# A change to a kernel

A Trainium2 kernel in raw Bass. Each change is traced through the code before it is run; then its result is given, and at the end why.

## The inputs

From the reference program:

~~~python
kernel_name = 'mk_rec_standalone_d1_rec_c916c6'
_drawn_inputs = setup_inputs
def setup_inputs(seed: int = 0):
    np.random.seed(seed)
    _w = jnp.asarray
    def _rec_inputs():
        import jax
        import jax.numpy as jnp
        _rk = jax.random.key(seed)
        r_embedded_features = -0.000611745 + 1.00059 * jax.random.normal(jax.random.fold_in(_rk, 1), (1024, 39, 16), jnp.float32)
        return r_embedded_features
    r_embedded_features = _rec_inputs()
    def _L0_rec_setup():
        import jax, jax.numpy as jnp
        import numpy as np
        B, F0, D = (4096, 39, 16)
        CIN = [128, 128, 128]
        def _cin_layer(X0, Xi, W, b):
            H = W.shape[0]
            F0_, Fi = (X0.shape[1], Xi.shape[1])
            Wr = W.reshape(H, F0_, Fi)
            return jnp.einsum('hjk,bjd,bkd->bhd', Wr, X0, Xi) + b[None, :, None]
        key = jax.random.key(seed)
        ks = jax.random.split(key, 4)
        x = jax.random.normal(ks[0], (B, F0, D), dtype=jnp.float32)
        fields = [F0] + CIN
        inp = {'embedded_features': x}
        for i in range(len(CIN)):
            cin = F0 * fields[i]
            cout = fields[i + 1]
            kw = jax.random.fold_in(ks[1], i)
            inp[f'W{i}'] = jax.random.normal(kw, (cout, cin), dtype=jnp.float32) / np.sqrt(cin)
            inp[f'b{i}'] = jnp.zeros((cout,), dtype=jnp.float32)
        return inp
    _L0_rec_all = _L0_rec_setup()
    _L0_rec_in = {k: v for k, v in _L0_rec_all.items() if k in ('W0', 'b0', 'W1', 'b1', 'W2', 'b2', )}
    del _L0_rec_all
    return {
        "r_embedded_features": r_embedded_features,
        "L0_rec_W0": _L0_rec_in["W0"],
        "L0_rec_b0": _L0_rec_in["b0"],
        "L0_rec_W1": _L0_rec_in["W1"],
        "L0_rec_b1": _L0_rec_in["b1"],
        "L0_rec_W2": _L0_rec_in["W2"],
        "L0_rec_b2": _L0_rec_in["b2"],
    }
def setup_inputs(seed=0):
    import zlib
    import numpy as np
    out = dict(_drawn_inputs(seed))
    spreads = {'L0_rec_b0': (0.0, 0.1), 'L0_rec_b1': (0.0, 0.1), 'L0_rec_b2': (0.0, 0.1)}
    factors = {}
    for name, (base, spread) in spreads.items():
        noise = np.random.default_rng([zlib.crc32(name.encode()), seed]).standard_normal(out[name].shape)
        drawn = base * np.exp(spread * noise) if base else spread * noise
        out[name] = jnp.asarray(drawn.astype(out[name].dtype))
    for name, factor in factors.items():
        out[name] = (out[name] * factor).astype(out[name].dtype)
    return out
~~~

## The kernel

This version passes the check below.

~~~python
from contextlib import ExitStack
import concourse.bass as bass
import numpy as np
from concourse import mybir
P = 128
BATCH, FIELDS, EMB = 1024, 39, 16
HID = 128
COLS = BATCH * EMB
TILE_B = P // EMB
STEP = 512
TILES = STEP // P
NSTEPS = COLS // STEP
PER_TRIP = 4
TRIPS = NSTEPS // PER_TRIP
TRIP_TILES = PER_TRIP * TILES
TRIP_B = TRIP_TILES * TILE_B
COPIES = P // FIELDS
ROWS = COPIES * FIELDS
SHIFTS = (FIELDS + 1) // 2
GROUPS = -(-SHIFTS // COPIES)
CJ = 4
CHUNKS = -(-FIELDS // CJ)
JX = FIELDS + 1
ACT_CHUNKS = tuple(range(0, CHUNKS, 2))
DVE_CHUNKS = tuple(range(1, CHUNKS, 2))
NA = len(ACT_CHUNKS)
ND = sum(min(CJ, FIELDS - CJ * c) for c in DVE_CHUNKS)
BANKS = 4
FORM_AT = [4 * g for g in range(GROUPS)]
ROUND_AT = [r + 1 for r in FORM_AT]
LOW_AT = [r + 2 for r in FORM_AT]
SUM_AT = [r + 6 for r in FORM_AT]
X1_AT = SUM_AT[-1] + 2
SPLIT_AT, PAIR_AT, SAVE_AT = 6, 2, 4
R_FROM, R_CHUNKS = CHUNKS + 6, 6
F32 = mybir.dt.float32
F32R = mybir.dt.float32r
ALU = mybir.AluOpType
ACT = mybir.ActivationFunctionType
AX_X = mybir.AxisListType.X
def fields_of(c):
    return slice(CJ * c, min(CJ * c + CJ, FIELDS))
def own_chunk(chunks, at):
    return min(t * CHUNKS + c for t in range(TILES) for c in chunks if t * CHUNKS + c >= at)
def act_through(tile, c):
    return NA * (tile + 1) + ACT_CHUNKS.index(c) + 1
def dve_through(tile, c):
    return ND * (tile + 1) + sum(fields_of(k).stop - fields_of(k).start for k in DVE_CHUNKS if k <= c)
def cin_kernel(nc, x_twice, x_rep, x_row, w0a, w0b, w1, w2, b0, b1, b2, out):
    with ExitStack() as ctx:
        def sb(name, shape, dt=F32):
            return ctx.enter_context(nc.sbuf_tensor(name, shape, dt))
        def psum(name, shape):
            return ctx.enter_context(nc.psum_tensor(name, shape, F32))
        def sem(name):
            return ctx.enter_context(nc.semaphore(name))
        y = [psum(f"y{b}", [P, CJ, HID]) for b in range(BANKS)]
        z = psum("z", [ROWS, STEP])
        x1_ps = psum("x1_ps", [P, STEP])
        pair_ps = psum("pair_ps", [P, TILE_B, JX])
        r_ps = psum("r_ps", [P, TRIP_B])
        w0_a = sb("w0_a", [ROWS, GROUPS, HID])
        w0_b = sb("w0_b", [ROWS, GROUPS, HID])
        w0_h = sb("w0_h", [ROWS, GROUPS, HID], F32R)
        w0_l = sb("w0_l", [ROWS, GROUPS, HID], F32R)
        w1_h = sb("w1_h", [P, FIELDS, HID], F32R)
        w1_l = sb("w1_l", [P, FIELDS, HID], F32R)
        w2_s = sb("w2_s", [P, FIELDS, HID])
        b0_s = sb("b0_s", [P, 1])
        b0_16 = sb("b0_16", [P, 1])
        b1_row = sb("b1_row", [P, HID])
        b2_s = sb("b2_s", [P, 1])
        b2_16 = sb("b2_16", [P, 1])
        xs = [sb(f"xs{p}", [ROWS, GROUPS, STEP]) for p in range(2)]
        xr = [sb(f"xr{p}", [ROWS, STEP]) for p in range(2)]
        xn = [sb(f"xn{p}", [P, TILES, JX]) for p in range(2)]
        xn_h = [sb(f"xn_h{p}", [P, TILES, JX], F32R) for p in range(2)]
        xn_l = [sb(f"xn_l{p}", [P, TILES, JX], F32R) for p in range(2)]
        diag_h = [sb(f"diag_h{p}", [P, TILES, TILE_B, JX], F32R) for p in range(2)]
        diag_l = [sb(f"diag_l{p}", [P, TILES, TILE_B, JX], F32R) for p in range(2)]
        x1_h = [sb(f"x1_h{p}", [P, STEP], F32R) for p in range(2)]
        x1_l = [sb(f"x1_l{p}", [P, STEP], F32R) for p in range(2)]
        z_h = [sb(f"z_h{p}", [ROWS, STEP], F32R) for p in range(2)]
        z_l = [sb(f"z_l{p}", [ROWS, STEP], F32R) for p in range(2)]
        acc_d = [sb(f"acc_d{p}", [P, 2, HID]) for p in range(2)]
        acc_a = [sb(f"acc_a{p}", [P, CJ, HID]) for p in range(2)]
        prod = [sb(f"prod{p}", [P, CJ, HID]) for p in range(NA - 1)]
        x2 = [sb(f"x2_{p}", [P, HID]) for p in range(2)]
        x2_h = [sb(f"x2_h{p}", [P, HID], F32R) for p in range(2)]
        x2_l = [sb(f"x2_l{p}", [P, HID], F32R) for p in range(2)]
        pair = sb("pair", [P, JX, TRIP_B])
        w1_f = pair[:, 0:FIELDS, :]
        out0 = sb("out0", [P, BATCH + STEP // EMB])
        out1 = sb("out1", [P, TRIP_B + BATCH])
        out2 = sb("out2", [P, TRIP_B + BATCH])
        s_w0_in = sem("s_w0_in")
        s_consts = sem("s_consts")
        s_w1 = [sem(f"s_w1_{q}") for q in range(CHUNKS)]
        s_w2 = sem("s_w2")
        s_x = [sem(f"s_x{p}") for p in range(2)]
        s_xn = [sem(f"s_xn{p}") for p in range(2)]
        s_diag = [sem(f"s_diag{p}") for p in range(2)]
        s_clear = sem("s_clear")
        s_w0 = sem("s_w0")
        s_w0h = sem("s_w0h")
        s_w0l = sem("s_w0l")
        s_w1h = sem("s_w1h")
        s_w1l = sem("s_w1l")
        s_ones = sem("s_ones")
        s_z = sem("s_z")
        s_zh = sem("s_zh")
        s_zl = sem("s_zl")
        s_sum0 = sem("s_sum0")
        s_x1h = sem("s_x1h")
        s_x1l = sem("s_x1l")
        s_out0 = sem("s_out0")
        s_y = [sem(f"s_y{b}") for b in range(BANKS)]
        s_dve = sem("s_dve")
        s_act = sem("s_act")
        s_chain = sem("s_chain")
        s_x2 = sem("s_x2")
        s_x2h = sem("s_x2h")
        s_x2l = sem("s_x2l")
        s_xnh = sem("s_xnh")
        s_xnl = sem("s_xnl")
        s_pair = sem("s_pair")
        s_pair_sb = sem("s_pair_sb")
        s_r = sem("s_r")
        s_out1 = sem("s_out1")
        s_out2 = sem("s_out2")
        s_last = sem("s_last")
        s_store = sem("s_store")
        block = ctx.enter_context(nc.Block())
        z_first = [z[:, :], y[0][0:ROWS, :, :].rearrange("p j h -> p (j h)")]
        LOW_AFTER = 2
        CHAIN = NA + 1
        XCOLS = x_twice.shape[1]
        X_LOADS, DIAG_LOADS = 16 * (COPIES + 1), 16 * 2 * TILE_B
        def filled(i, q):
            return PER_TRIP * TILES * CHUNKS // BANKS * i + q // BANKS + 1
        @block.sync
        def _(sp):
            def load_x(g, par):
                cols = bass.ds(g * STEP, STEP)
                for c in range(COPIES):
                    rows = x_twice[c:c + FIELDS, cols]
                    src = bass.AP(tensor=rows.tensor, offset=rows.offset,
                                  ap=[[XCOLS, FIELDS], [COPIES * XCOLS, GROUPS], [1, STEP]])
                    sp.dma_start(xs[par][c * FIELDS:(c + 1) * FIELDS, :, :], src).then_inc(s_x[par], 16)
                sp.dma_start(xr[par][:, :], x_rep[:, cols]).then_inc(s_x[par], 16)
            def load_xn(g, par):
                sp.dma_start(xn[par][:, :, :], x_row[bass.ds(g * P, P), :, :]).then_inc(s_xn[par], 16)
            def place_diag(g, par):
                sp.wait_ge(s_xnl, g + 1)
                for diag, parts in ((diag_h, xn_h), (diag_l, xn_l)):
                    for b in range(TILE_B):
                        rows = slice(b * EMB, (b + 1) * EMB)
                        sp.dma_start(diag[par][rows, :, b, :].bitcast(F32),
                                     parts[par][rows, :, :].bitcast(F32)).then_inc(s_diag[par], 16)
            for dst, src in ((w0_a, w0a), (w0_b, w0b)):
                sp.dma_start(dst[:, :, :].rearrange("p g m -> p (g m)"), src).then_inc(s_w0_in, 16)
            load_x(0, 0)
            sp.dma_start(b0_s[:, :], b0.rearrange("(h o) -> h o", o=1)).then_inc(s_consts, 16)
            sp.dma_start(b2_s[:, :], b2.rearrange("(h o) -> h o", o=1)).then_inc(s_consts, 16)
            sp.dma_start(b1_row[:, :], b1.rearrange("(o h) -> o h", o=1).to_broadcast([P, HID])).then_inc(s_consts, 16)
            load_xn(0, 0)
            w1_v = w1.rearrange("k (j h) -> k j h", h=HID)
            for q in range(CHUNKS):
                sp.dma_start(w1_f[:, fields_of(q), :], w1_v[:, fields_of(q), :]).then_inc(s_w1[q], 16)
            sp.dma_start(w2_s[:, :, :].rearrange("p j h -> p (j h)"), w2).then_inc(s_w2, 16)
            sp.wait_ge(s_clear, 4)
            place_diag(0, 0)
            with sp.Fori(0, TRIPS) as i:
                for a in range(PER_TRIP):
                    g, par = PER_TRIP * i + a + 1, (a + 1) % 2
                    sp.wait_ge(s_out0, g)
                    load_x(g, par)
                    sp.wait_ge(s_dve, TILES * ND * (g - 1) + ND)
                    sp.wait_ge(s_act, TILES * NA * (g - 1) + NA)
                    load_xn(g, par)
                    place_diag(g, par)
            sp.wait_ge(s_last, 1)
            sp.dma_start(out[0], out0[:, 0:BATCH]).then_inc(s_store, 16)
            sp.wait_ge(s_out1, TRIPS + 1)
            sp.dma_start(out[1], out1[:, TRIP_B:]).then_inc(s_store, 16)
            sp.wait_ge(s_out2, TRIPS + 2)
            sp.dma_start(out[2], out2[:, TRIP_B:]).then_inc(s_store, 16)
            sp.wait_ge(s_store, 48)
        @block.tensor
        def _(pe):
            def split_matmul(out_, w_h, w_l, m_h, m_l, start, stop):
                pe.matmul(out_, w_h, m_h, start=start, stop=False)
                pe.matmul(out_, w_h, m_l, start=False, stop=False)
                return pe.matmul(out_, w_l, m_h, start=False, stop=stop)
            def sum_products(g, odd, t):
                par = (odd + t) % 2
                pe.wait_ge(s_zl, GROUPS * g + t + 1)
                if t == 0:
                    pe.wait_ge(s_out0, g + 1)
                split_matmul(x1_ps[:, :], w0_h[:, t, :], w0_l[:, t, :], z_h[par][:, :], z_l[par][:, :],
                             t == 0, t == GROUPS - 1).then_inc(s_sum0, 1)
            def layer1(i, a, t, c):
                q = (a * TILES + t) * CHUNKS + c
                bank = q % BANKS
                tile, before = TRIP_TILES * i + (q - BANKS) // CHUNKS, (q - BANKS) % CHUNKS
                if before in ACT_CHUNKS:
                    pe.wait_ge(s_act, act_through(tile, before))
                else:
                    pe.wait_ge(s_dve, dve_through(tile, before))
                js, cols = fields_of(c), slice(t * P, t * P + P)
                split_matmul(y[bank][:, 0:js.stop - js.start, :], x1_h[a % 2][:, cols], x1_l[a % 2][:, cols],
                             w1_h[:, js, :], w1_l[:, js, :], True, True).then_inc(s_y[bank], 1)
            def pair_sums(tile, u):
                pe.wait_ge(s_x2l, tile + 3)
                pe.wait_ge(s_pair_sb, tile + 3)
                par, t = u // TILES % 2, u % TILES
                split_matmul(pair_ps[:, :, :], x2_h[u % 2][:, :], x2_l[u % 2][:, :],
                             diag_h[par][:, t, :, :], diag_l[par][:, t, :, :], True, True).then_inc(s_pair, 1)
            def layer2(i, js):
                if js.start == 0:
                    pe.wait_ge(s_pair_sb, TRIP_TILES * i + 3)
                    pe.wait_ge(s_out2, i + 1)
                for j in range(js.start, js.stop):
                    last = pe.matmul(r_ps[:, :], w2_s[:, j, :], pair[:, j, :],
                                     start=(j == 0), stop=(j == FIELDS - 1))
                if js.stop == FIELDS:
                    last.then_inc(s_r, 1)
            pe.wait_ge(s_w0h, 1)
            pe.wait_ge(s_w0l, 1)
            for t in range(GROUPS):
                sum_products(0, 0, t)
            pe.wait_ge(s_clear, 5)
            pe.wait_ge(s_w1h, CHUNKS)
            pe.wait_ge(s_w1l, CHUNKS)
            pe.wait_ge(s_w2, 16)
            with pe.Fori(0, TRIPS) as i:
                for a in range(PER_TRIP):
                    g = PER_TRIP * i + a + 1
                    pe.wait_ge(s_x1l, g)
                    for t in range(TILES):
                        u = a * TILES + t
                        for c in range(CHUNKS):
                            r = t * CHUNKS + c
                            if r in SUM_AT:
                                sum_products(g, a + 1, SUM_AT.index(r))
                            if c == PAIR_AT:
                                if t == 2:
                                    pe.wait_ge(s_diag[a % 2], DIAG_LOADS * (PER_TRIP // 2 * i + a // 2 + 1))
                                pair_sums(TRIP_TILES * i + u - 2, (u - 2) % TRIP_TILES)
                            n = u * CHUNKS + c - R_FROM
                            if 0 <= n < R_CHUNKS:
                                layer2(i, slice(n * FIELDS // R_CHUNKS, (n + 1) * FIELDS // R_CHUNKS))
                            layer1(i, a, t, c)
            pair_sums(TRIPS * TRIP_TILES - 2, TRIP_TILES - 2)
            pair_sums(TRIPS * TRIP_TILES - 1, TRIP_TILES - 1)
            layer2(TRIPS, slice(0, FIELDS))
        @block.scalar
        def _(act):
            def round_z(g, odd, t, z=z[:, :]):
                par = (odd + t) % 2
                act.wait_ge(s_z, GROUPS * g + t + 1)
                if not isinstance(g, int) or t > 1:
                    act.wait_ge(s_sum0, GROUPS * g + t - 1)
                act.activation(z_h[par][:, :], z, ACT.Copy).then_inc(s_zh, 1)
            def round_x1(g, par):
                act.wait_ge(s_sum0, GROUPS * g + GROUPS)
                act.activation(x1_h[par][:, :], x1_ps[:, :], ACT.Identity, bias=b0_s[:, 0:1]).then_inc(s_x1h, 1)
            def weigh(i, a, t, c):
                q = (a * TILES + t) * CHUNKS + c
                bank = q % BANKS
                tile = TRIP_TILES * i + a * TILES + t
                k = ACT_CHUNKS.index(c)
                if k == 0:
                    act.wait_ge(s_x2, tile + 1)
                    dst = acc_a[t % 2]
                else:
                    act.wait_ge(s_chain, CHAIN * tile + k)
                    dst = prod[k - 1]
                act.wait_ge(s_y[bank], filled(i, q))
                for s in range(CJ):
                    last = act.activation(dst[:, s, :], y[bank][:, s, :], ACT.Copy,
                                          scale=xn[a % 2][:, t, CJ * c + s:CJ * c + s + 1])
                last.then_inc(s_act, 1)
            def round_x2(tile, par):
                act.wait_ge(s_x2, tile + 3)
                act.activation(x2_h[par][:, :], x2[par][:, :], ACT.Copy).then_inc(s_x2h, 1)
            def round_xn(g, par, loads):
                act.wait_ge(s_xn[par], loads)
                act.activation(xn_h[par][:, :, :], xn[par][:, :, :], ACT.Copy).then_inc(s_xnh, 1)
            def save_pair(tile, u):
                act.wait_ge(s_pair, tile + 3)
                act.activation(pair[:, :, TILE_B * u:TILE_B * u + TILE_B],
                               pair_ps[:, :, :].rearrange("k b j -> k j b"), ACT.Copy).then_inc(s_pair_sb, 1)
            act.wait_ge(s_w0, 1)
            act.activation(w0_h[:, :, :], w0_a[:, :, :], ACT.Copy).then_inc(s_w0h, 1)
            act.activation(prod[-1][0:ROWS, 0, 0:2], w0_a[:, 0, 0:2], ACT.Copy).then_inc(s_act, NA)
            act.activation(prod[-1][0:ROWS, 1, 0:2], w0_a[:, 0, 0:2], ACT.Copy).then_inc(s_pair_sb, 1)
            act.wait_ge(s_consts, 3 * 16)
            for q in range(CHUNKS):
                if q < GROUPS:
                    round_z(0, 0, q, z_first[q % 2])
                if q == GROUPS:
                    round_x1(0, 0)
                act.wait_ge(s_w1[q], 16)
                act.activation(w1_h[:, fields_of(q), :], w1_f[:, fields_of(q), :], ACT.Copy).then_inc(s_w1h, 1)
            round_xn(0, 0, 16)
            act.wait_ge(s_w1l, CHUNKS)
            act.wait_ge(s_ones, 1)
            with act.Fori(0, TRIPS) as i:
                for a in range(PER_TRIP):
                    g = PER_TRIP * i + a + 1
                    act.wait_ge(s_xn[a % 2], 16 * (PER_TRIP // 2 * i + a // 2) + 16)
                    for t in range(TILES):
                        u = a * TILES + t
                        for c in ACT_CHUNKS:
                            r = t * CHUNKS + c
                            for k in range(GROUPS):
                                if r == own_chunk(ACT_CHUNKS, ROUND_AT[k]):
                                    round_z(g, a + 1, k)
                            if r == own_chunk(ACT_CHUNKS, X1_AT):
                                round_x1(g, (a + 1) % 2)
                            if c == SPLIT_AT:
                                round_x2(TRIP_TILES * i + u - 1, (u - 1) % 2)
                            if (t, c) == (2, 0):
                                round_xn(g, (a + 1) % 2, 16 * (PER_TRIP // 2 * i + (a + 1) // 2 + 1))
                            if c == SAVE_AT:
                                if u == 2:
                                    act.wait_ge(s_out1, i + 1)
                                save_pair(TRIP_TILES * i + u - 2, (u - 2) % TRIP_TILES)
                            weigh(i, a, t, c)
            round_x2(TRIPS * TRIP_TILES - 1, 1)
            save_pair(TRIPS * TRIP_TILES - 2, TRIP_TILES - 2)
            save_pair(TRIPS * TRIP_TILES - 1, TRIP_TILES - 1)
        @block.vector
        def _(dve):
            def form_z(g, par, t, z=z[:, :]):
                dve.tensor_tensor(z, xs[par][:, t, :], xr[par][:, :], ALU.mult).then_inc(s_z, 1)
            def low_z(g, odd, t, z=z[:, :]):
                par = (odd + t) % 2
                dve.wait_ge(s_zh, GROUPS * g + t + 1)
                dve.tensor_tensor(z_l[par][:, :], z, z_h[par][:, :].bitcast(F32),
                                  ALU.subtract).then_inc(s_zl, 1)
            def low_x1(g, par):
                dve.wait_ge(s_x1h, g + 1)
                dve.scalar_tensor_tensor(out=x1_l[par][:, :], in0=x1_ps[:, :], scalar=b0_s[:, 0:1],
                                         in1=x1_h[par][:, :].bitcast(F32), op0=ALU.add,
                                         op1=ALU.subtract).then_inc(s_x1l, 1)
                dve.tensor_reduce(out0[:, bass.ds(g * (STEP // EMB), STEP // EMB)],
                                  x1_ps[:, :].rearrange("h (b d) -> h b d", d=EMB), AX_X,
                                  ALU.add).then_inc(s_out0, 1)
            def low_xn(par):
                dve.tensor_tensor(xn_l[par][:, :, :], xn[par][:, :, :], xn_h[par][:, :, :].bitcast(F32),
                                  ALU.subtract).then_inc(s_xnl, 1)
            def weigh(i, a, t, c):
                q = (a * TILES + t) * CHUNKS + c
                bank = q % BANKS
                tile = TRIP_TILES * i + a * TILES + t
                done = dve_through(tile - 1, DVE_CHUNKS[-1])
                for s in range(fields_of(c).stop - fields_of(c).start):
                    x = xn[a % 2][:, t, CJ * c + s:CJ * c + s + 1]
                    f = CJ * DVE_CHUNKS.index(c) + s
                    acc = acc_d[t % 2][:, f % 2, :]
                    if f == 0:
                        dve.wait_ge(s_x2, tile + 1)
                    if s == 0:
                        dve.wait_ge(s_y[bank], filled(i, q))
                    if f > 1:
                        dve.wait_ge(s_dve, done + f - 1)
                    if f == 1:
                        step = dve.tensor_scalar(acc, y[bank][:, s, :], x, None, ALU.mult)
                    else:
                        step = dve.scalar_tensor_tensor(out=acc, in0=y[bank][:, s, :], scalar=x,
                                                        in1=acc if f else b1_row[:, :],
                                                        op0=ALU.mult, op1=ALU.add)
                    step.then_inc(s_dve, 1)
            def save_out1(i):
                dve.wait_ge(s_pair_sb, TRIP_TILES * i + 3)
                dve.tensor_scalar(out1[:, bass.ds(i * TRIP_B, TRIP_B)], pair[:, FIELDS, :], 1.0, None,
                                  ALU.mult).then_inc(s_out1, 1)
            def save_out2(i):
                dve.wait_ge(s_r, i + 1)
                dve.tensor_scalar(out2[:, bass.ds(i * TRIP_B, TRIP_B)], r_ps[:, :], b2_16[:, 0:1], None,
                                  ALU.add).then_inc(s_out2, 1)
            dve.memset(pair[:, FIELDS, :], 0.0).then_inc(s_ones, 1)
            dve.wait_ge(s_w0_in, 2 * 16)
            dve.tensor_tensor(w0_a[:, :, :], w0_a[:, :, :], w0_b[:, :, :], ALU.add).then_inc(s_w0, 1)
            dve.wait_ge(s_w0h, 1)
            dve.tensor_tensor(w0_l[:, :, :], w0_a[:, :, :], w0_h[:, :, :].bitcast(F32),
                              ALU.subtract).then_inc(s_w0l, 1)
            dve.wait_ge(s_consts, 3 * 16)
            dve.tensor_scalar(b0_16[:, :], b0_s[:, :], float(EMB), None, ALU.mult).then_inc(s_out0, 1)
            dve.tensor_scalar(b2_16[:, :], b2_s[:, :], float(EMB), None, ALU.mult).then_inc(s_out2, 1)
            dve.wait_ge(s_x[0], X_LOADS)
            form_z(0, 0, 0, z_first[0])
            for t in range(GROUPS):
                if t + 1 < GROUPS:
                    if t > 0:
                        dve.wait_ge(s_zl, t)
                    form_z(0, 0, t + 1, z_first[(t + 1) % 2])
                if t > 1:
                    dve.wait_ge(s_sum0, t - 1)
                low_z(0, 0, t, z_first[t % 2])
            low_x1(0, 0)
            dve.wait_ge(s_xnh, 1)
            low_xn(0)
            dve.memset(acc_d[1][:, 0, 0:2], 0.0).then_inc(s_dve, ND)
            dve.wait_ge(s_out2, 1)
            with dve.Fori(0, TRIPS) as i:
                for a in range(PER_TRIP):
                    g, par = PER_TRIP * i + a + 1, (a + 1) % 2
                    dve.wait_ge(s_xn[a % 2], 16 * (PER_TRIP // 2 * i + a // 2) + 16)
                    for t in range(TILES):
                        u = a * TILES + t
                        for c in DVE_CHUNKS:
                            r = t * CHUNKS + c
                            for k in range(GROUPS):
                                if r == own_chunk(DVE_CHUNKS, LOW_AT[k]):
                                    low_z(g, a + 1, k)
                            for k in range(GROUPS):
                                if r == own_chunk(DVE_CHUNKS, FORM_AT[k]):
                                    if k == 0:
                                        dve.wait_ge(s_x[par], X_LOADS * (PER_TRIP // 2 * i + (a + 1) // 2 + 1))
                                    dve.wait_ge(s_zl, GROUPS * g + k)
                                    form_z(g, par, k)
                            if r == own_chunk(DVE_CHUNKS, X1_AT + 1):
                                low_x1(g, par)
                            if (t, c) == (2, 3):
                                dve.wait_ge(s_xnh, g + 1)
                                low_xn(par)
                            if (u, c) == (1, 7):
                                save_out1(i)
                            if (u, c) == (2, 3):
                                save_out2(i)
                            weigh(i, a, t, c)
            dve.wait_ge(s_out0, NSTEPS + 2)
            dve.tensor_scalar(out0[:, 0:BATCH], out0[:, 0:BATCH], b0_16[:, 0:1], None, ALU.add).then_inc(s_last, 1)
            save_out1(TRIPS)
            save_out2(TRIPS)
        @block.gpsimd
        def _(pool):
            def add(out_, in0, in1, done):
                pool.wait_ge(s_chain, done)
                return pool.tensor_tensor(out_, in0, in1, ALU.add)
            def low_x2(tile, par):
                pool.wait_ge(s_x2h, tile + 2)
                pool.tensor_tensor(x2_l[par][:, :], x2[par][:, :], x2_h[par][:, :].bitcast(F32),
                                   ALU.subtract).then_inc(s_x2l, 1)
            for diag in diag_h + diag_l:
                pool.memset(diag[:, :, :, :].bitcast(F32), 0.0).then_inc(s_clear, 1)
            pool.memset(x2[1][:, :], 0.0).then_inc(s_x2, 2)
            pool.memset(x2_h[0][:, :].bitcast(F32), 0.0).then_inc(s_clear, 1)
            pool.memset(x2_l[0][:, :].bitcast(F32), 0.0).then_inc(s_x2l, 1)
            pool.memset(acc_a[1][:, 0, 0:2], 0.0).then_inc(s_chain, CHAIN)
            for q in range(CHUNKS):
                pool.wait_ge(s_w1h, q + 1)
                pool.tensor_tensor(w1_l[:, fields_of(q), :], w1_f[:, fields_of(q), :],
                                   w1_h[:, fields_of(q), :].bitcast(F32), ALU.subtract).then_inc(s_w1l, 1)
            with pool.Fori(0, TRIPS) as i:
                for u in range(TRIP_TILES):
                    tile, par = TRIP_TILES * i + u, u % 2
                    whole, half = acc_a[par][:, :, :], acc_a[par][:, 0:2, :]
                    chained = CHAIN * (tile + 1)
                    for k in range(NA - 1):
                        pool.wait_ge(s_act, act_through(tile, ACT_CHUNKS[k + 1]))
                        add(whole, whole, prod[k][:, :, :], chained + k).then_inc(s_chain, 1)
                        if k == LOW_AFTER:
                            low_x2(tile - 1, 1 - par)
                    add(half, half, acc_a[par][:, 2:4, :], chained + NA - 1).then_inc(s_chain, 1)
                    pool.wait_ge(s_dve, dve_through(tile, DVE_CHUNKS[-1]))
                    add(half, half, acc_d[par][:, :, :], chained + NA).then_inc(s_chain, 1)
                    add(x2[par][:, :], acc_a[par][:, 0, :], acc_a[par][:, 1, :],
                        chained + CHAIN).then_inc(s_x2, 1)
            low_x2(TRIPS * TRIP_TILES - 1, 1)
def kernel(r_embedded_features, L0_rec_W0, L0_rec_b0, L0_rec_W1, L0_rec_b1, L0_rec_W2, L0_rec_b2):
    import concourse.bacc as bacc
    from concourse.bass_utils import run_bass_kernel_spmd
    x = np.asarray(r_embedded_features)
    f32 = x.dtype
    padded = COLS + STEP
    columns = np.zeros((FIELDS, padded), f32)
    columns[:, :COLS] = x.transpose(1, 0, 2).reshape(FIELDS, COLS)
    x_twice = np.concatenate([columns, columns])
    x_rep = np.tile(columns, (COPIES, 1))
    x_row = np.zeros((NSTEPS + 1, P, TILES, JX), f32)
    x_row[:NSTEPS, :, :, :FIELDS] = x.transpose(0, 2, 1).reshape(NSTEPS, TILES, P, FIELDS).transpose(0, 2, 1, 3)
    x_row[:, :, :, FIELDS] = 1.0
    w0 = np.asarray(L0_rec_W0).reshape(HID, FIELDS, FIELDS)
    w0a = np.zeros((ROWS, GROUPS, HID), f32)
    w0b = np.zeros((ROWS, GROUPS, HID), f32)
    for shift in range(SHIFTS):
        t, c = divmod(shift, COPIES)
        for k in range(FIELDS):
            row, other = c * FIELDS + k, (k + shift) % FIELDS
            w0a[row, t] = w0[:, k, other]
            if shift:
                w0b[row, t] = w0[:, other, k]
    def by_k(w):
        return w.reshape(HID, FIELDS, HID).transpose(2, 1, 0).reshape(HID, FIELDS * HID)
    given = {
        "x_twice": x_twice, "x_rep": x_rep, "x_row": x_row.reshape((NSTEPS + 1) * P, TILES, JX),
        "w0a": w0a.reshape(ROWS, -1), "w0b": w0b.reshape(ROWS, -1),
        "w1": by_k(np.asarray(L0_rec_W1)), "w2": by_k(np.asarray(L0_rec_W2)),
        "b0": np.asarray(L0_rec_b0), "b1": np.asarray(L0_rec_b1), "b2": np.asarray(L0_rec_b2),
    }
    given = {name: np.ascontiguousarray(a) for name, a in given.items()}
    nc = bacc.Bacc("TRN2", target_bir_lowering=False, num_devices=1)
    aps = [nc.dram_tensor(name, a.shape, mybir.dt.from_np(a.dtype), kind="ExternalInput").ap()
           for name, a in given.items()]
    out = nc.dram_tensor("out", (3, HID, BATCH), F32, kind="ExternalOutput").ap()
    cin_kernel(nc, *aps, out)
    got = run_bass_kernel_spmd(nc, [given], core_ids=[0]).results[0]["out"]
    return got.transpose(2, 0, 1).reshape(BATCH, 3 * HID)
~~~

## The check

Each version is built for the chip and then run in the instruction-level simulator with its race detector on. The run must end, and the outputs must be finite and agree with the reference within bounds. A version can fail by a data race, a semaphore race, a deadlock, NaN or inf, wrong values, a read of memory that it has not written, or a refusal by the build. The simulator fills memory that was never written with NaN and refuses most reads of bytes that still belong to an earlier tile. The race detector takes semaphore waits and drains, with what follows from them, as order. Queue order serves between TensorE's matmuls and transposes, except in the row-tile case below; on another engine it does not order a compute instruction's write after an earlier compute instruction's read, whatever the distance. It also counts as data races, when nothing orders them, two engines on one PSUM bank and 32-partition quadrant, reads included; two matmuls from different row tiles of one tiling mode into one bank and quadrant; and two Pool instructions in which different Q7 cores both read or both write the same 16 partitions, the cores being counted from each operand's start partition. A wait on an engine's compute instruction covers its earlier compute instructions. Most reads of SBUF or PSUM bytes last written under another tensor's name are refused, padding included.

## Change 1, to the kernel above

~~~diff
--- before.py
+++ after.py
@@ -170,11 +170,12 @@
             sp.dma_start(w2_s[:, :, :].rearrange("p j h -> p (j h)"), w2).then_inc(s_w2, 16)
             sp.wait_ge(s_clear, 4)
             place_diag(0, 0)
+            load_x(1, 1)
             with sp.Fori(0, TRIPS) as i:
                 for a in range(PER_TRIP):
                     g, par = PER_TRIP * i + a + 1, (a + 1) % 2
-                    sp.wait_ge(s_out0, g)
-                    load_x(g, par)
+                    sp.wait_ge(s_out0, g + 1)
+                    load_x(g + 1, 1 - par)
                     sp.wait_ge(s_dve, TILES * ND * (g - 1) + ND)
                     sp.wait_ge(s_act, TILES * NA * (g - 1) + NA)
                     load_xn(g, par)
@@ -476,7 +477,7 @@
     from concourse.bass_utils import run_bass_kernel_spmd
     x = np.asarray(r_embedded_features)
     f32 = x.dtype
-    padded = COLS + STEP
+    padded = COLS + 2 * STEP
     columns = np.zeros((FIELDS, padded), f32)
     columns[:, :COLS] = x.transpose(1, 0, 2).reshape(FIELDS, COLS)
     x_twice = np.concatenate([columns, columns])
~~~

### Trace

1. The hunks, in order.
- Hunk 1a: adds `load_x(1, 1)` on SP after `place_diag(0, 0)`; writes `xs[1]`, `xr[1]`, adds 64 to `s_x[1]`.
- Hunk 1b: the loop wait becomes `s_out0 >= g + 1` and the load becomes `load_x(g + 1, 1 - par)`; touches `xs`, `xr`, `s_x`, `s_out0`, and the position of `load_xn` and `place_diag` behind that wait.
- Hunk 2: `padded` becomes 16384 + 1024 = 17408; changes the shapes of `columns`, `x_twice`, `x_rep` and `XCOLS`.

2. Constants. NSTEPS = 32, TRIPS = 8, COPIES = 3, GROUPS = 7, CHUNKS = 10, NA = 5, ND = 4+4+4+4+3 = 19, X_LOADS = 64, DIAG_LOADS = 256. FORM_AT = 0, 4, ..., 24; SUM_AT[-1] = 30; X1_AT = 32. DVE runs `low_x1(g, par)` at `own_chunk(DVE_CHUNKS, 33)` = 33, that is t = 3, c = 3.

3. Bounds. The last trip has g = 32 and loads step 33: columns 16896 to 17407, inside 17408. The rows reach 2 + 38 + 18 = 58 of 78. `x_row` uses its own shape and `load_xn(g, par)` is unchanged. The access stays in bounds.

4. Parity and counts of `s_x`. Step g + 1 goes to buffer 1 - par = (g + 1) % 2, consistent with the reader. DVE waits `X_LOADS * (PER_TRIP // 2 * i + (a + 1) // 2 + 1)`: g = 1 needs `s_x[1]` 64 (the new prologue load), g = 2 needs `s_x[0]` 128, g = 3 needs `s_x[1]` 128, g = 32 needs `s_x[0]` 64 × 17 = 1088. These match the loads issued per buffer.

5. The new prologue load. Does anything else use `xs[1]` or `xr[1]` first? Its first reader is `form_z(1, 1, 0)`, behind `s_x[1] >= 64`; no earlier access exists.

6. What `s_out0` counts. `b0_16` adds 1, `low_x1(0, 0)` makes 2, and `low_x1(g)` makes g + 2. The final `dve.wait_ge(s_out0, NSTEPS + 2)` = 34 agrees. So `s_out0 >= g + 1` means `low_x1(g - 1)` has finished. For g = 1 that is the prologue call; for g >= 2 it is issued in DVE step g - 1 at r = 33.

7. Overwrite of `xs`. `load_x(g + 1)` overwrites the buffer read by `form_z(g - 1)`, which DVE issues at r <= 25 of step g - 1, before `low_x1(g - 1)`. A wait on an engine's compute instruction covers its earlier compute instructions, so `sp.wait_ge(s_out0, g + 1)` orders the write. It also places the new `s_x` increments after the DVE wait on the previous value of that semaphore.

8. The instructions behind the raised wait. In SP iteration g, `load_xn(g, par)` and `place_diag(g, par)` now follow `s_out0 >= g + 1`; before they needed only g. Does `low_x1(g - 1)` depend on them? DVE step g - 1 starts with a wait on `s_xn[a % 2]` for xn(g - 2), and at (t, c) = (2, 3) waits `s_xnh >= g`, which needs `round_xn(g - 1)` and so `load_xn(g - 1)` from SP iteration g - 1. PE step g - 1 at t = 2 waits on `s_diag[a % 2]` for diag(g - 2), from iteration g - 2. All come from earlier iterations.

9. First trips by hand.
- g = 1: SP waits `s_out0 >= 2` (prologue, needing only loads already issued), loads step 2, waits `s_dve >= 19` and `s_act >= 5` (the prologue increments), loads xn(1), then waits `s_xnl >= 2`, given by `low_xn` in DVE step 1 at r = 23. DVE step 1 needs x(1) and diag(0), both from the prologue.
- g = 2: SP waits `s_out0 >= 3`, `low_x1(1)` at r = 33 of step 1. It needs `round_x1(1)`, hence `s_sum0 >= 14`, hence `form_z(1)` on x(1); PE's own `s_out0 >= 2` is met. SP then waits `s_dve >= 95` = 19 × 5, the end of step 1, and `s_act >= 25`; neither needs xn(2) or diag(1). The end of DVE step 1 comes after r = 33, so the raised wait is implied by a wait that already stood before `load_xn`.

10. Middle and last trips. g = 17: `s_out0 >= 18` at step 16, r = 33; `s_dve >= 76 × 16 + 19 = 1235` is the end of step 16, again later. x(17) was issued in iteration 16, before DVE step 17 needs it. g = 32: `s_out0 >= 33` is reached, the maximum being 34. No cycle forms.

11. The extra load of step 33 into `xs[1]`, `xr[1]`. It follows `low_x1(31)`, which covers `form_z(31)`, the last reader; nothing reads or writes those buffers afterwards. `s_x[1]` ends at 17 × 64 = 1088, while the highest wait on it is g = 31: 64 × 16 = 1024, passed before the load is issued. Nobody waits for this load; it is issued before all of step 32 and the stores, and its data is unused.

12. Weighing. Bounds, counts, ordering and progress all close, and the values read per step are unchanged. The riskiest new access is `load_x(g + 1, 1 - par)` over the buffer read by `form_z(g - 1)`, closed by `sp.wait_ge(s_out0, g + 1)`. The unwaited final load is a small residual risk. The forecast is a pass.

Verdict before the run: it passes the check (chance of passing: 90 in 100).

### Result

The version failed with a semaphore race.

~~~text
SemaphoreRace: The program ends on core 0 but no engine of the core is ordered after these semaphore increments. Wait for each on core 0 before the program ends (a plain Pool drain also waits for Pool's own DMAs):
  semaphore $114 s_x1: SP (I-270) (incremented it to 1040), SP (I-275) (incremented it to 1056), SP (I-280) (incremented it to 1072), SP (I-281) (incremented it to 1088)
~~~

## Trying a fix

Step 11 noted that nobody waits for the step 33 load, yet accepted it. SP (I-270), (I-275), (I-280) and (I-281) take `s_x1` from 1024 to 1088. `load_x(g + 1, 1 - par)` at g = 32 issues them; some engine must wait for 1088.

~~~diff
--- before.py
+++ after.py
@@ -188,4 +188,5 @@
             sp.dma_start(out[2], out2[:, TRIP_B:]).then_inc(s_store, 16)
             sp.wait_ge(s_store, 48)
+            sp.wait_ge(s_x[1], X_LOADS * (NSTEPS // 2 + 1))
         @block.tensor
         def _(pe):
~~~

SP waits for 64 × 17 = 1088, exactly the final total of `s_x[1]`, so its last four increments gain an ordered engine before the program ends. `s_x[0]` also ends at 1088, which DVE waits for at g = 32. The new wait cannot deadlock: all 17 loads per buffer are issued by then and nothing follows it. The remaining risk is a fault hidden behind this message, which step 7's ordering makes unlikely. Chance of passing: 93 in 100.

The patched version passed the check.

The run confirms that SP's wait for 1088 gives the increments the order that the check asked for; the patched version was not run on a chip. It cures the fault: the load stays, unused, and the prefetch keeps its full reach, at the price of one wait after the stores. `place_diag` at g = 32 likewise takes `s_diag[0]` to 4352 against a highest wait of 4096, which the check accepts.

## Why change 1 failed

The message gives the rule: some engine must be ordered after every increment it lists before the program ends. Before the change, the last `load_x` filled buffer 0 and DVE's `s_x[par]` wait took its full count.

Likely only the checker objects. The Trainium skill, "DMA: Bandwidth & Descriptors", has a completion increment land after its DMA engine's earlier writes, and the later 128-partition stores use all 16 engines.

The trace in hindsight. Step 11 had both numbers and closed with "it is issued before all of step 32 and the stores, and its data is unused." That rests on issue order and names no closing line. "Before all of step 32" is not shown either: DVE step 32 starts with a wait for xn(31), and the first waits that follow from this load's place in the SP queue are those at t = 2 that need `load_xn` of step 32. Step 12 said that bounds, counts, ordering and progress "all close", though the counts of step 11, 1088 against 1024, do not, and reduced the matter to "a small residual risk". The untested assumption was that unawaited increments are harmless when the data has no reader.

The check text lists a semaphore race as a failure and takes waits and drains as order; that unordered increments at program end are such a race comes from the message. Comparing the two versions would have shown the loss: before the change every `load_x` met a DVE wait at its full count, and after it four DMAs met none. Step 4 matched waits to loads up to step 32 and stopped there. The patched version adds the missing match for step 33.

To carry over. When a prefetch is moved one step further ahead, compare the final value of its DMA semaphore with the highest wait on it. A trailing load that nothing reads loses the consumer's wait that used to cover it, and its increments can be left unordered at program end.
